# A change to a kernel

A Trainium2 kernel in Tile. Each change is traced through the code before it is run; then its result is given, and at the end why.

## The inputs

From the reference program:

~~~python
kernel_name = 'mk_gnn_resnorm_d1_gnn_r8_608c05'
~~~

The reference program's inputs, by name, type and shape:

~~~text
x: float32 [6250, 256]
src: int32 [200000]
dst: int32 [200000]
L0_gnn_W_gc: float32 [256, 256]
L0_gnn_b_gc: float32 [256]
L0_gnn_W_res: float32 [256, 256]
L0_gnn_b_res: float32 [256]
L0_gnn_Wg: float32 [256, 64]
L0_gnn_bg: float32 [64]
L0_gnn_w1: float32 [64, 256, 512]
L0_gnn_b1: float32 [64, 512]
L0_gnn_w2: float32 [64, 512, 256]
L0_gnn_b2: float32 [64, 256]
L0_gnn_gamma: float32 [256]
L0_gnn_beta: float32 [256]
~~~

## The kernel

This version passes the check below. Parts that the changes do not touch are left out, as marked.

~~~python
from contextlib import ExitStack
import concourse.bass as bass
import concourse.tile as tile
from concourse import mybir
from concourse.bass import ds
from concourse.masks import make_identity
from concourse._compat import with_exitstack
F32 = mybir.dt.float32
F32R = mybir.dt.float32r
BF16 = mybir.dt.bfloat16
FP16 = mybir.dt.float16
I32 = mybir.dt.int32
# ... lines 13 to 20 left out
PSUM = bass.MemoryType.PSUM
# ... lines 22 to 26 left out
N = 6250
# ... lines 28 to 36 left out
NGR = 1568
NGU = -(-NE // 128)
WIN = 128
# ... lines 40 to 44 left out
UNIT = 0.25
UNIT_CODE, CLASS_CODE = 13 << 2, 8 << 2
NU = -(-NT // 3)
# ... lines 48 to 61 left out
LEVELS = 64
def _place(r):
    return r + sum(min(r, h) for h in HAVE), 1 + sum(r < h for h in HAVE), next(s for a, s in SIZES if r < a)
SYNCED = mybir.DependencyInfo(mybir.DependencyClass.Sync, mybir.DependencyReason.DATA)
def _node(g):
    return N * min(1.0, g * 128 / NE) ** 2
def _plan():
    def density(g):
        return NE / (2.0 * (N * max(_node(g), 0.5)) ** 0.5)
    def spread(g, k):
        return _node(g + k) - _node(g) + (4.2 * (128.0 * k) ** 0.5 / density(g + k) if k else 0.0)
    def span(g, k):
        return 1.0 + spread(g, k)
# ... lines 75 to 87 stand in the diff
                    n += 1
                if not fits(g, k, w, n):
                    continue
                n = min(n, (OPENING if g == 0 else SECOND if g < 2 * SECOND else NGU) // k)
# ... lines 92 to 97 left out
        dense.append((g, k, w, n))
# ... lines 99 to 101 left out
    while g < NGU:
        k = 1
        while g + k < NGU and span(g, k + 1) <= WIN:
            k += 1
        gather.append((g, k))
        g += k
    return dense, gather
DENSE, GATHER = _plan()
GD = GATHER[0][0]
ND = len(DENSE)
WMAX = max(c[2] for c in DENSE)
NPM = -(-max(c[3] for c in DENSE) // 8) * 8
# ... lines 114 to 120 stand in the diff
BELOW = [max(0, int(_node(c[0]) - MARGIN) // TP) for c in DENSE]
ABOVE = [NT] + [-(-int(_node(c[0]) + WIN + MARGIN) // TP) for c in GATHER[:-1]]
LOW = [b * TP for b in BELOW] + [0] * len(GATHER)
HIGH = [N] * ND + [a * TP - WIN for a in ABOVE[1:]] + [N]
@with_exitstack
def gnn_moe_kernel(ctx, tc, x_in, x_turned, src, dst, bases, nexts, firsts, parts, lasts, runs, W_gc, b_gc, W_res, b_res, Wg, bg, w1, b1, w2, b2,
                   gamma, beta, out):
    nc = tc.nc
    V, S, G, T = nc.vector, nc.scalar, nc.gpsimd, nc.tensor
    def floor_div(o, v, by):
        V.tensor_scalar(o, v, 1.0 / by, 0.5 / by - 0.5, op0=ALU.mult, op1=ALU.add)
        V.tensor_scalar(o, o, MAGIC, MAGIC, op0=ALU.add, op1=ALU.subtract)
    def node_rows(ap, t0, n):
        return ap[t0 * TP:(t0 + n) * TP, :].rearrange("(t p) d -> p t d", p=TP)
# ... lines 135 to 144 left out
    dram = ctx.enter_context(tc.tile_pool(name="dram", bufs=1, space=DRAM))
# ... lines 146 to 148 left out
    x_dram = dram.tile([N, D], F32, name="x_dram")
    mis_dram = dram.tile([128, NGR], F32, name="mis_dram")
    y_dram = dram.tile([2 * N + 128 * COLS, D], F32, name="y_dram")
    const = ctx.enter_context(tc.tile_pool(name="const", bufs=1))
# ... lines 153 to 155 left out
    G.iota(iota_f, pattern=[[1, 128]], base=0, channel_multiplier=0,
           allow_small_or_imprecise_dtypes=True)
    iota_2 = const.tile([128, max(128, NU * WMAX), 2], BF16, name="iota_2")
    V.tensor_copy(iota_2[:, :128, :], iota_f[:, :, None].to_broadcast([128, 128, 2]))
    for a in range(128, NU * WMAX, 128):
        m = min(128, NU * WMAX - a)
        V.tensor_scalar(iota_2[:, a:a + m, :], iota_f[:, :m, None].to_broadcast([128, m, 2]), float(a), None, op0=ALU.add)
    pidx = const.tile([128, 1], F32, name="pidx")
    G.iota(pidx, pattern=[[0, 1]], base=0, channel_multiplier=1,
           allow_small_or_imprecise_dtypes=True)
# ... lines 166 to 170 left out
    with tc.using_default_side("right"):
        keeping = tc.tile_pool(name="keep", bufs=1)
# ... lines 173 to 180 left out
    with tc.tile_pool(name="edges", bufs=1) as ep, \
            tc.tile_pool(name="ps_s", bufs=1, space=PSUM) as ps_s, \
            tc.tile_pool(name="ps_g", bufs=1, space=PSUM) as ps_g, ExitStack() as later:
        srcg = ep.tile([128, NGR - GD], I32, name="srcg")
        nc.scalar.dma_start(out=srcg, in_=src[:, GD:])
        key = ep.tile([128, NQ * PAIRS], BF16, name="key")
        place_in = ep.tile([128, NQ * PAIRS], U16, name="place_in")
        floor_in = ep.tile([128, TP, 2], U16, name="floor_in")
        keyg = ep.tile([128, NGR - GD], FP16, name="keyg")
# ... lines 190 to 195 left out
        s_out = ep.tile([TP, NT], F32, name="s_out")
        some = ep.tile([1, 1], I32, name="some")
# ... lines 198 to 203 left out
                .to_broadcast([128, n // 2, m, 2])
        def hot_pairs(o, t, c0, n, m):
            V.tensor_tensor(o, pairs(t, c0, n, m),
# ... lines 207 to 213 stand in the diff
            to = p + EARLY_P // 2 if p < KEPT - EARLY_P // 2 else p - KEPT + EARLY_P // 2 if p < KEPT else p
            pair_of[p] = ep.tile([TP, 2, 2 * D], F32R, name=f"h{p}", tag=f"h{to}")
        for p in range(KEPT - EARLY_P // 2):
            new_pair(p)
        quad_of = [ep.tile([128, 4, 2, TP], F32, name=f"x{q}", tag=f"h{KEPT + q}", padded_shape=[128, 4, 2, 128])
# ... lines 219 to 223 left out
        def projected(t0, bank, w):
            to = bank[:TP, :].rearrange("p (u d) -> p u d", u=2)
            for u in range(2):
                for k in range(2):
                    T.matmul(to[:, u, :], quad_of[(t0 + u) // 4][:, (t0 + u) % 4, k, :], w[:, k, :], start=(k == 0), stop=(k == 1))
            return to
# ... lines 230 to 234 left out
        with tc.tile_pool(name="late", bufs=1) as lp, tc.tile_pool(name="both", bufs=2) as bp, \
                tc.tile_pool(name="deg", bufs=1) as dp, tc.tile_pool(name="hot", bufs=2) as hp, \
                tc.tile_pool(name="ps_deg", bufs=1, space=PSUM) as ps_deg, \
                tc.tile_pool(name="ps_a", bufs=2, space=PSUM) as ps_a:
            ones = dp.tile([128, NC], F32, name="ones")
            V.memset(ones, 1.0)
            following = lp.tile([128, NGR], F32, name="following", tag="dst")
            hi = lp.tile([128, NGR], F32, name="hi", tag="b")
            zeros = lp.tile([128, D + 2], F32, name="zeros")
            unfit = lp.tile([128, GD], FP16, name="unfit")
            fit = lp.tile([128, NGR - GD], FP16, name="fit")
            kd_all = dp.tile([128, NQ * PAIRS], FP16, name="kd")
            kd, kc = kd_all[:, :GD], key[:, :GD]
            srcf = dp.tile([128, NGR], F32, name="srcf")
            CG, NOW = 56, 64
            HEAD = 3 * CG
# ... lines 251 to 257 left out
            part = dp.tile([128, 2, ND], F32, name="part")
            G.dma_start(out=part, in_=parts.rearrange("p (k c) -> p k c", k=2))
# ... lines 260 to 276 left out
            past = upmost[:, :NGR - GD]
            rows_w = dp.tile([128, 2, ND], F32, name="rows_w")
            a, wides = 0, []
            for c, (g0, k, w, n) in enumerate(DENSE):
                if c == ND - 1 or DENSE[c + 1][2] != w:
                    G.memset(wide[:, DENSE[a][0]:g0 + k * n], float(w - 1))
                    wides.append((DENSE[a][0], g0 + k * n, w))
                    S.activation(rows_w[:, 0, a:c + 1], ones[:, a:c + 1], AF.Copy, scale=float(w - 1))
                    a = c + 1
            S.activation(rows_w[:, 1, :], rows_w[:, 0, :], AF.Copy, scale=-1.0, bias=float(WIDE - 1))
# ... lines 287 to 292 left out
            if GD % PAIRS:
# ... lines 294 to 308 left out
            code = dp.tile([128, NGR], U16, name="code")
            upper = dp.tile([128, NGR], U16, name="upper")
# ... lines 311 to 332 left out
            steps = dp.tile([128, LEVELS, 2], F32, name="steps")
            G.memset(steps[:, :, 0:1], -32.0)
            for a in range(0, LEVELS, 8):
                G.memset(steps[:, a:a + 8, 1:2], (256.0 if a < LEVELS // 2 else -256.0) / (1 << a // 8 % 4))
            G.memset(steps[:, LEVELS // 2 - 1, 1:2], -2.0)
# ... lines 338 to 345 left out
            def windows():
# ... lines 347 to 356 left out
                V.tensor_tensor(pos, part[:, 0, :], first[:, :ND], ALU.subtract)
                G.tensor_tensor(okc, okc, first[:, :ND], ALU.subtract)
                G.tensor_tensor(okc, okc, rows_w[:, 0, :], ALU.add)
                G.tensor_tensor(part[:, 1, :], part[:, 1, :], part[:, 0, :], ALU.subtract)
            def off_parts():
                V.tensor_tensor(away[:, 0, :], part[:, 1, :], rows_w[:, 0, :], ALU.is_gt)
                V.tensor_scalar(away[:, 1, :], part[:, 1, :], 0.0, None, op0=ALU.is_lt)
# ... lines 364 to 384 left out
            def residual(t0):
                pr = projected(t0, ps_a.tile([128, 512], F32, name="pr"), w_res)
                rx = bp.tile([TP, 2, D], F32, name="rx")
                S.copy(rx, pr)
                node_dma(nc.sync, False, rx, node_rows(r_dram, t0, 2))
# ... lines 390 to 396 stand in the diff
                8: lambda: V.tensor_tensor(kd, dstf[:, :GD], base, ALU.subtract),
                10: lambda: V.scalar_tensor_tensor(kc, kd, 0.0, upmost, op0=ALU.max, op1=ALU.min),
                12: lambda: V.tensor_tensor(unfit, kc, kd, ALU.not_equal),
                16: lambda: S.activation(kd, unfit, AF.Copy, accum_out=nmis[:, 0:1]),
                17: lambda: S.activation(mf[:, :GD], unfit, AF.Copy, scale=-4.0 * FAR, bias=4.0 * FAR),
                18: lambda: V.tensor_scalar(past, keyg, 0.0, None, op0=ALU.is_ge),
                20: lambda: V.scalar_tensor_tensor(fit, keyg, float(WIN), past, op0=ALU.is_lt, op1=ALU.mult),
                21: lambda: S.activation(past, fit, AF.Copy, accum_out=nmis[:, 1:2]),
                22: lambda: S.activation(mf[:, GD:], fit, AF.Copy, scale=FAR),
                24: lambda: G.dma_start(out=mis_dram, in_=mf),
# ... lines 407 to 414 stand in the diff
                V.tensor_tensor(hot_row, pairs(code, c0, CG, LEVELS),
                                floors[:, None, :, :].to_broadcast([128, CG // 2, LEVELS, 2]), ALU.max)
                hot_col = hp.tile([128, CG // 2, NT, 2], BF16, name="hot_col")
                V.tensor_tensor(hot_col, pairs(hi_b, c0, CG, NT),
                                tiles_2[:, None, :, :].to_broadcast([128, CG // 2, NT, 2]), ALU.is_equal)
                bytes_of = hot_row.bitcast(FP8).rearrange("p c m (r b) -> p c m r b", r=2)
                if i == 2:
                    split(HEAD, NGR)
# ... lines 423 to 425 left out
                    V.tensor_scalar(past_1, hi_b[:, :NQ * PAIRS], 2.0 * NU, None, op0=ALU.is_ge)
                    V.scalar_tensor_tensor(third, hi_b[:, :NQ * PAIRS], 4.0 * NU, past_1, op0=ALU.is_ge, op1=ALU.add, saturate=False)
                    class_in = upper.bitcast(BF16)[:, :NQ * PAIRS]
                    V.tensor_scalar(class_in, third, float(CLASS_CODE), float((1 << 8) + UNIT_CODE), op0=ALU.mult, op1=ALU.add)
                    V.scalar_tensor_tensor(place_in, lo_t[:, :NQ * PAIRS], 256.0, class_in, op0=ALU.mult, op1=ALU.add)
                    V.scalar_tensor_tensor(past_1, third, -2.0 * NU, hi_b[:, :NQ * PAIRS], op0=ALU.mult, op1=ALU.add)
                    for g, h, w in wides:
                        S.activation(wide[:, g:h], past_1[:, g:h], AF.Copy, scale=0.5 * w)
# ... lines 434 to 440 left out
                if i == 8:
                    G.tensor_tensor(bsum, bsum, bres, ALU.add)
                if i in masks:
# ... lines 444 to 461 stand in the diff
                    nc.scalar.dma_start(out=z_dram[6272:ACW, :], in_=zeros[:ACW - 6272, :])
                if i % 3 == 2 and 5 <= i <= 23:
                    r = (i - 2) // 3 * 7
# ... lines 465 to 469 left out
                if i == 7:
                    S.activation(keyg[:, NGU - GD:], dstf[:, NGU:], AF.Copy)
                if i == NGR // CG - 1:
# ... lines 473 to 478 left out
            V.tensor_mul(rise[:, 1:, :], rise[:, 1:, :], steps[:, :LEVELS - 1, :])
# ... lines 480 to 487 left out
            V.tensor_scalar_max(s_out, pd, 1.0)
            S.activation(s_out, s_out, AF.Sqrt)
            off_windows()
            V.reciprocal(s_out, s_out)
# ... lines 492 to 508 left out
        def ranked(o, tmp, pick, rk, n):
            first = V.tensor_tensor(tmp, pick, rk[:, :, None, :].to_broadcast([TP, n, 2, E]), ALU.mult).ins
            with nc.allow_low_precision(reason="whole numbers up to 124"):
                V.tensor_reduce(o.rearrange("p j t -> p t j"), tmp, AX.X, ALU.add)
            return first
        def add_to_nodes(res, idx):
            G.indirect_dma_start(out=z_dram[:, :], out_offset=bass.IndirectOffsetOnAxis(ap=idx, axis=0),
# ... lines 516 to 522 stand in the diff
            lo_bufs = [hc.tile([128, PAIRS // 2, 128, 2], U16, name=f"lo{i}", bufs=1) for i in range(3)]
            for lo in lo_bufs:
                G.memset(lo[:, :, TP:, :], 0)
                G.memset(lo[:, :, TP:TP + 1, :], UNIT_CODE)
            after = xs.tile([TP, 2, D + 2], F32, name="z")[:, 0, :TP]
            G.tensor_scalar(after, iota_f[:TP, :TP], -1.0, pidx[:TP], op0=ALU.add, op1=ALU.is_equal)
# ... lines 529 to 541 stand in the diff
            NR = 8
            ring = []
            for i in range(NR):
                r = rp.tile([128, 2 * D + 2], F32R, name=f"r{i}")
                G.memset(f32(r[:, 2 * D:2 * D + 1]), 1.0)
                G.memset(f32(r[:, 2 * D + 1:]), 0.0)
                ring.append(r)
            G.memset(words[1], 0)
# ... lines 550 to 552 left out
            def add_rows(pg, r, hot, first, last):
                T.matmul(pg, hot, r[:, D:], start=first, stop=False)
                T.matmul(pg[:, :D], hot, r[:, :D], start=False, stop=last)
            def rows_of(col, name):
                to = rsp.tile([WIN, WIN], F32, name=name)
                V.tensor_scalar(to, iota_f, shift[:, col:col + 1], None, op0=ALU.is_equal)
                return to
            def sums_done(res, c):
                row = nc.values_load(base_i[0:1, c:c + 1], engines=(SP_E,), min_val=0, max_val=N,
# ... lines 562 to 568 stand in the diff
            def halves(t):
                p = t // 2
                ps = early_p[p // 2][:, p % 2] if p < EARLY_P else projected(t - 1, (banks[1], spare_bank)[p % 2], w_gc)
                scaled = p < EARLY_P and p % 2
# ... lines 573 to 578 stand in the diff
                for u in range(2):
                    if scaled:
                        G.tensor_tensor(rows[u][:, D:], ps[:, u, :], f32(rows[u][:, :D]), ALU.subtract)
                    else:
                        V.scalar_tensor_tensor(rows[u][:, D:], ps[:, u, :], s_out[:, t - 1 + u:t + u],
# ... lines 584 to 586 left out
            def steps_of(p):
                if p not in held_rows:
                    return
                rows = held_rows.pop(p)
                bank = ps_c.tile([128, 512], F32, name="pc")[:TP].rearrange("p (u d) -> p u d", u=2)
                for u in range(2):
                    for k in range(2):
                        T.matmul(bank[:, u, :], back, rows[u][:, k * D:(k + 1) * D], start=(k == 0), stop=(k == 1))
                if p not in pair_of:
                    new_pair(p)
                S.copy(pair_of[p][:, :, :D], bank)
                V.tensor_tensor(pair_of[p][:, :, D:], bank, f32(pair_of[p][:, :, :D]), ALU.subtract)
# ... lines 599 to 617 left out
            groups = [(c, j, i) for c, (g0, k, w, n) in enumerate(DENSE) for j in range(n) for i in range(k)]
            hots, los = {}, {}
            row_sums = cp.tile([NU, WIN], F32R, name="row_sums")
            two = cp.tile([NU, 2], F32R, name="two")
            G.memset(f32(two), 1.0)
            def lo_of(q):
                if q < NQ:
                    lo = lo_bufs[q % 3]
                    V.tensor_tensor(lo[:, :, :TP, :], pairs(place_in, q * PAIRS, PAIRS, TP),
                                    floor_in[:, None, :, :].to_broadcast([128, PAIRS // 2, TP, 2]), ALU.max)
                    los[q] = lo.bitcast(WIDE8).rearrange("p c m (r b) -> p c m r b", r=2)
            def hot_of(q):
                if q < NQ:
                    m = NU * max(DENSE[groups[g][0]][2] for g in range(q * PAIRS, min(q * PAIRS + PAIRS, GD)))
                    hots[q] = hc.tile([128, PAIRS // 2, m, 2], BF16, name="hotk", padded_shape=[128, PAIRS // 2, NU * WMAX, 2])
                    hot_pairs(hots[q], key, q * PAIRS, PAIRS, m)
            making = {1: lo_of, 5: hot_of}
            def put_in(to, pc):
                return S.activation(to, pc, AF.Copy, scale=1.0 / UNIT)
            def apart(c, i, t0, t1):
                b, u = t0 // NU, t0 % NU
# ... lines 639 to 677 stand in the diff
                                              skip_runtime_bounds_check_because="clipped to the window")
                        put = put_in(words[c % 2][:, :, 1:w], pc[:, :, 1:])
                        to, had = words[c % 2][:, :, 0:1], words[(c - 1) % 2][:, :, ds(step, 1)]
# ... lines 681 to 702 stand in the diff
                if t % 12 == 7 and 0 <= 4 * (c - 1) + t // 12 <= YR:
                    zero_rows(4 * (c - 1) + t // 12)
                if t == 1:
                    nc.sync.dma_start(out=row_sums.bitcast(I32), in_=words[c % 2][TP:TP + 1, :, :WIN])
                if t == 24:
                    V.tensor_copy(row_sums, row_sums.bitcast(I32))
                if t == 30:
# ... lines 710 to 712 left out
                    S.activation(live["resd"][:, D:], by, AF.Copy, scale=ok)
# ... lines 714 to 720 left out
            def read_right():
# ... lines 722 to 724 left out
                bank = banks[ND % 2]
                T.transpose(bank[:, :128], whole.to_broadcast([128, 128]), ident)
                T.transpose(bank[:, 128:128 + TP], each.to_broadcast([TP, 128]), ident[:TP, :TP])
                V.tensor_reduce(unread, bank[:, :128], AX.X, ALU.add)
                V.tensor_tensor(unread, bank[:, 128:129], unread, ALU.is_equal)
# ... lines 730 to 748 left out
            def x_load(rows_z, rows_r, n):
                z = xs.tile([TP, 2, D + 2], F32, name="z")
                xr = xs.tile([TP, 2, D], F32, name="xr2")
                node_dma(nc.sync, True, z[:, :n, :], rows_z)
                node_dma(nc.sync, True, xr[:, :n, :], rows_r)
                return z, xr
            def x_make(z, xr, n, rows_x):
                s_in = xs.tile([TP, 2], F32, name="s_in")
                def roots():
                    V.tensor_scalar_max(s_in[:, :n], z[:, :n, D], 1.0)
                    S.activation(s_in[:, :n], s_in[:, :n], AF.Sqrt)
                def biased():
                    V.tensor_tensor(xr[:, :n, :], xr[:, :n, :], bsum[:, None, :].to_broadcast([TP, n, D]), ALU.add)
                    V.reciprocal(s_in[:, :n], s_in[:, :n])
                def scaled(u):
                    V.scalar_tensor_tensor(xr[:, u, :], z[:, u, :D], s_in[:, u:u + 1], xr[:, u, :],
                                           op0=ALU.mult, op1=ALU.add)
                    if u == n - 1:
                        node_dma(nc.sync, False, xr[:, :n, :], rows_x)
                return [roots, biased] + [lambda u=u: scaled(u) for u in range(n)]
            def x_turn(bank, xr, n):
                for u in range(n):
                    for k in range(2):
                        T.transpose(bank[:, (2 * u + k) * TP:(2 * u + k + 1) * TP], xr[:, u, k * 128:(k + 1) * 128],
                                    ident[:TP, :TP])
                xT = xs.tile([128, 4 * TP], F32, name="xT", bufs=1)
                S.copy(xT[:, :2 * n * TP], bank[:, :2 * n * TP])
                return xT
            def x_logits(bank, xT, n):
                for u in range(n):
                    for k in range(2):
                        T.matmul(bank[:TP, u * E:(u + 1) * E], xT[:, (2 * u + k) * TP:(2 * u + k + 1) * TP],
                                 wgate[:, k, :], start=(k == 0), stop=(k == 1))
            def x_top(bank, n, to, toi):
# ... lines 783 to 785 left out
                def biased():
                    V.tensor_tensor(logit[:, :n, :], bank[:TP, :n * E].rearrange("p (t e) -> p t e", t=n),
# ... lines 788 to 794 left out
                def copied():
                    V.tensor_copy(to, best[:, :n, :2])
                    V.tensor_copy(toi, besti[:, :n, :2])
                return [biased, largest, places, copied]
            def x_rank(bank, n, toi, ranks, counted, picks):
# ... lines 800 to 803 left out
                turned = bank[:, 128:128 + n * (TP + 1)].rearrange("p (t c) -> p t c", t=n)
                def cast():
                    V.tensor_copy(eb, toi)
                def multiplied():
                    for j in range(2):
                        T.matmul(bank[:TP, :n * E], below_b, pick[:, :, j, :], start=(j == 0), stop=(j == 1))
                    for u in range(n):
                        T.matmul(turned[:, u, :], pick[:, u].rearrange("p j e -> p (j e)"), ident_1, start=True, stop=True)
                def summed():
                    live["ranked"] = ranked(ranks, tmp, pick, bank[:TP, :n * E].rearrange("p (t e) -> p t e", t=n), n)
                def copied():
                    c = S.copy(counted, turned[:, :, TP]).ins
                    tc.add_manual_dep(c, live["ranked"].name, SYNCED, reason="one bank, one engine at a time")
# ... lines 817 to 819 left out
            def x_next(c):
# ... lines 821 to 828 left out
                    return
                live["x"] = (t0, *x_load(node_rows(z_dram, t0, 2), node_rows(r_dram, t0, 2), 2))
            def x_step(c, t):
# ... lines 832 to 844 stand in the diff
                        live["xT"] = (now[0], x_turn(bank, now[2], 2))
                    if c and (c, t) != (ND - 1, 30):
                        x_next(c)
                if u == logits and "xT" in live:
                    x_logits(bank, live["xT"][1], 2)
                if u == tops[0] and "xT" in live:
                    t0 = live.pop("xT")[0]
                    live["steps"] = x_top(bank, 2, top[:, t0:t0 + 2, :], topi[:, t0:t0 + 2, :])
                    live["at_x"] = t0
                if u in tops and live.get("steps"):
                    live["steps"].pop(0)()
                if u == ranks[0] and "at_x" in live:
                    t0 = live.pop("at_x")
                    live["steps"] = x_rank(bank, 2, topi[:, t0:t0 + 2, :], rank_in[:, :, t0:t0 + 2],
                                           count_in[:, t0:t0 + 2], pick_t[:, t0:t0 + 2, :])
# ... lines 860 to 865 stand in the diff
                made_of = 1
                cuts = [0, 9, NU, NU + 9, 2 * NU, 2 * NU + 8, NT]
                def both(t):
                    if t < NT:
                        halves(t)
                    steps_of(t // 2 - 1)
                for q in range(2):
                    lo_of(q)
                    hot_of(q)
                for _ in range(2):
                    both(made_of)
                    made_of += 2
# ... lines 878 to 886 stand in the diff
                for c in range(1, ND):
                    g0, k, w, n = DENSE[c]
                    for j in range(n):
                        at = 1 + j * 34 // n if c == 1 else NT * (c - 2) + 35 + j * NT // n
                        for g in range(g0 + j * k, g0 + j * k + k):
                            if g % PAIRS == 0 or g == g0:
                                run = todo.setdefault(at, [])
                            run.append(g)
                def spent(c):
                    if c >= ND:
                        return 13.0, 5.0
                    g0, k, w, n = DENSE[c]
                    return 13.9 + n * k * (0.02 + 0.0071 * w), 5.0 + n * (0.19 + k * (0.105 + 0.0089 * w))
                def step_us(c):
                    te, ve = (0.7 * a + 0.3 * b for a, b in zip(spent(c + 1), spent(c + 2)))
                    return max(te / 0.83, ve / 0.78) / NT
                for c in range(ND):
                    for t in range(NT):
                        for g in todo.get(NT * c + t, []):
                            yield 0.0, lambda g=g: count(g)
                        for at, p in ((41, 0), (43, 1), (46, 2), (48, 3), (51, 4), (54, 5)):
                            d = c + 1 if at < NT else c
                            if t == at % NT and 0 < d < ND:
                                yield 0.0, lambda d=d, p=p: apart(d, p, cuts[p], cuts[p + 1])
                        if c == 0 and made_of <= NT + 1:
                            yield 1.4, lambda t=made_of: both(t)
                            made_of += 2
                            if made_of > NT + 1:
                                yield 0.0, begin_rows
# ... lines 916 to 921 stand in the diff
            rows = [(i, g) for i, (g0, k) in reversed(list(enumerate(GATHER))) for g in range(g0, g0 + k)]
            before_rows = next(i for i, (_, run) in enumerate(work) if run is begin_rows)
            lead = sum(us for us, _ in work[:before_rows]) + LEAD
            every = (sum(us for us, _ in work) - lead - 5.0) / len(rows)
            batch = {}
            def hot_rows(n):
                if n >= len(rows):
                    return
                i, g = rows[n]
                m = min(HB, GATHER[i][0] + GATHER[i][1] - g)
                hot = hg.tile([128, HB, WIN], F32R, name="hot")
# ... lines 933 to 939 stand in the diff
                if g == g0:
                    live["pg"] = ps_g.tile([WIN, D + 2], F32, name="pg", padded_shape=[WIN, 512])
                hot, further = batch.pop(n)
                if further is not None:
                    hot_rows(further)
                top = i == len(GATHER) - 1
                add_rows(live["pg"], ring[n % NR], hot, g == g0, top and g == g0 + k - 1)
# ... lines 947 to 963 left out
            for us, run in work:
                run()
                now += us
                while n < len(rows) and now > max(lead + n * every, held):
                    gather(n)
                    n += 1
                    if n < len(rows) and rows[n][0] != rows[n - 1][0]:
                        held = now + HOLD
# ... lines 972 to 977 left out
            ge = later.enter_context(tc.tile_pool(name="gen", bufs=1))
# ... lines 979 to 988 left out
            with tc.For_i(0, n_groups, 1) as gi:
# ... lines 990 to 1004 left out
                pe = ps_c.tile([128, 2, 128], F32, name="pe", tag="pc", padded_shape=[128, 2, 256])
# ... lines 1006 to 1020 left out
                with tc.For_i(0, n_win, 1):
                    at = ge.tile([128, 1], F32, name="at")
# ... lines 1023 to 1027 left out
                    hot = hg.tile([128, WIN], F32R, name="hot_e", tag="hot", padded_shape=[128, HB * WIN])
# ... lines 1029 to 1034 left out
            with tc.For_i(0, NT, 1) as ti:
                def rows_at(ap):
                    return ap[0:N, :].rearrange("(t p) d -> t p d", p=TP)[ds(ti, 1)].rearrange("t p d -> p t d")
                z, xr = x_load(rows_at(z_dram), rows_at(r_dram), 1)
# ... lines 1039 to 1041 left out
                most = ge.tile([TP, 1, 2], F32, name="most")
# ... lines 1043 to 1087 left out
    before = rt.tile([128, NT + 1], F32, name="before")
# ... lines 1089 to 1094 left out
    G.iota(dump, pattern=[[128, COLS]], base=2 * N + 1, channel_multiplier=1,
           allow_small_or_imprecise_dtypes=True)
# ... lines 1097 to 1126 left out
        S.activation(q_p, q, AF.Copy, scale=digit[:, j:j + 1])
# ... lines 1128 to 1140 left out
        for t0, j in UNITS:
# ... lines 1142 to 1156 left out
        V.scalar_tensor_tensor(idp, idf, 0.0, dump, op0=ALU.is_equal, op1=ALU.mult)
# ... lines 1158 to 1172 left out
    def turn(t):
# ... lines 1174 to 1192 left out
    def slots(o, n, ranks):
# ... lines 1194 to 1198 left out
        carry = past[:, :, o:o + n]
        V.tensor_scalar(carry, s, 128.0, None, op0=ALU.is_ge)
# ... lines 1201 to 1215 left out
        t0, j = u
# ... lines 1217 to 1228 left out
    for t0 in range(ta, tb, 2):
# ... lines 1230 to 1244 left out
    for k, (t0, z) in enumerate(zs.items()):
# ... lines 1246 to 1264 left out
        for t0 in range(a, b, 10):
# ... lines 1266 to 1274 left out
        V.max(out=best[:, t, :], in_=logit[:, t, :])
        V.max_index(out=besti[:, t, :], in_max=best[:, t, :], in_values=logit[:, t, :])
# ... lines 1277 to 1309 left out
    V.scalar_tensor_tensor(scr, own_p, own, lower, op0=ALU.is_equal, op1=ALU.mult, accum_out=place)
# ... lines 1311 to 1313 left out
        V.scalar_tensor_tensor(first_b, place, float(h), first_b if k else place, op0=ALU.min, op1=ALU.add)
    first_m = rt.tile([128, 2], BF16, name="first_m")
    V.tensor_scalar(first_m, part_of, first_b, None, op0=ALU.mult)
# ... lines 1317 to 1330 left out
        V.scalar_tensor_tensor(lack, past, float(c), lack if k else blk, op0=ALU.is_ge, op1=ALU.add)
    col = rt.tile([TP, 2, NT], F32, name="col")
    V.scalar_tensor_tensor(col, past, 1.0, blk, op0=ALU.add, op1=ALU.add)
    V.scalar_tensor_tensor(col, lack, float(MOST), col, op0=ALU.is_lt, op1=ALU.mult)
# ... lines 1335 to 1346 left out
    def layer_weights(at, engines=(SP_E,)):
# ... lines 1348 to 1352 left out
    def layer_bias(at, er=None):
# ... lines 1354 to 1399 left out
    V.tensor_scalar(g1, g2, 1.0, None, op0=ALU.add)
# ... lines 1401 to 1426 left out
    with tc.tile_pool(name="ex", bufs=2) as xp, \
            tc.tile_pool(name="ps_t", bufs=1, space=PSUM) as ps_t, \
            tc.tile_pool(name="ps_h", bufs=4, space=PSUM) as ps_h, \
            tc.tile_pool(name="ps_y", bufs=2, space=PSUM) as ps_y:
        written = []
        def free_of_last(w):
            written.append(w)
            if len(written) > AHEAD:
                for u in written[-AHEAD:-1]:
                    tc.declare_no_dep(w, u, reason="different rows of y_dram")
                tc.add_manual_dep(w, written[-AHEAD - 1].name, SYNCED, reason="the fourth write before")
# ... lines 1438 to 1488 left out
            py = ps_y.tile([128, D], F32, name="py")
# ... lines 1490 to 1498 left out
                py = ps_y.tile([128, D], F32, name="py")
# ... lines 1500 to 1510 left out
        def columns(tab, e):
# ... lines 1512 to 1515 left out
        def slotted():
            rows = [rows_in(columns(ids, e), slots_of_turn[e]) for e in range(EARLY)]
            xgTs = [turned_in(rows[0], slots_of_turn[0])]
            for e in range(-1, E):
# ... lines 1520 to 1528 left out
                if e >= 0:
                    alone = turns[e] not in beside and turns[e] not in beside.values()
                    to = columns(dest, e)
# ... lines 1532 to 1566 left out
        with tc.For_i(0, n_left, 1), tc.tile_pool(name="all", bufs=1) as ap:
            with tc.For_i(0, E, 1) as r:
# ... lines 1569 to 1580 left out
                with tc.For_i(0, FULL, 1) as i:
                    idc = xp.tile([128, 1], I32, name="idc")
                    V.tensor_copy(idc, ids8[:, ds(i, 1)])
                    to = xp.tile([128, 1], I32, name="toc")
# ... lines 1585 to 1587 left out
    with tc.tile_pool(name="fin", bufs=1) as fp, tc.tile_pool(name="gat", bufs=7) as gp, \
            tc.tile_pool(name="fl", bufs=2) as fl, \
            tc.tile_pool(name="ps_m", bufs=1, space=PSUM) as ps_m, \
            tc.tile_pool(name="ps_f", bufs=6, space=PSUM) as ps_f, tc.manual_schedule():
# ... lines 1592 to 1597 left out
        for t0 in range(0, NT, 2):
# ... lines 1599 to 1613 left out
                offsets[p] = ps_f.tile([TP, 2, D], F32, name="offset")
# ... lines 1615 to 1624 left out
        scale = fp.tile([TP, D], F32, name="scale")
        V.scalar_tensor_tensor(scale, pv, 1.0 / N, msq, op0=ALU.mult, op1=ALU.subtract)
        V.tensor_scalar(scale, scale, 0.0, BN_EPS, op0=ALU.max, op1=ALU.add)
# ... lines 1628 to 1634 left out
        part = {}
        groups, t0 = [], 0
# ... lines 1637 to 1684 left out
def kernel(**inputs):
# ... lines 1686 to 1692 left out
    def put(name, a):
        arrays[f"in_{name}_dram"] = a
        args.append(nc.dram_tensor(f"in_{name}_dram", a.shape, _mybir.dt.from_np(a.dtype), kind="ExternalInput").ap())
# ... lines 1696 to 1732 left out
~~~

## The check

Each version is built for the chip and then run in the instruction-level simulator with its race detector on. The run must end, and the outputs must be finite and agree with the reference within bounds. A version can fail by a data race, a semaphore race, a deadlock, NaN or inf, wrong values, a read of memory that it has not written, or a refusal by the build. The simulator fills memory that was never written with NaN and refuses most reads of bytes that still belong to an earlier tile. Tile gives a tile its slot at its first write; tiles of one tag take their slots in the order in which the code first writes them, while other ready work may be reordered; a deadlock over slots is found when the kernel is built.

## Change 1, to the kernel above

~~~diff
--- before.py
+++ after.py
@@ -75,13 +75,13 @@
     def fits(g, k, w, n):
         return span(g + (n - 1) * k, k) <= w and spread(g, (n - 1) * k) + 1.0 + w <= WIDE and span(g, n * k) <= WIN
     def cost(k, w, n):
-        te = (13.8 + n * k * (0.027 + 0.0071 * w)) / 0.83
-        ve = (4.0 + n * (0.19 + k * (0.105 + 0.0089 * w))) / 0.8
-        return max(te, ve, (8.5 + n * 0.35) / 0.83)
+        te = (14.2 + n * k * (0.02 + 0.0071 * w)) / 0.83
+        ve = (5.0 + n * (0.19 + k * (0.105 + 0.0089 * w))) / 0.78
+        return max(te, ve, (10.5 + n * (0.15 + w * 0.013)) / 0.75)
     dense, g, us = [], 0, 10.0
     while us < (NGU - g) * 1.45:
         best = None
-        for w in range(2, 11):
+        for w in range(2, 13):
             for k in range(1, 12):
                 n = 1
                 while fits(g, k, w, n + 1):
@@ -114,7 +114,7 @@
 NC = ND + len(GATHER)
 PAIRS = 8
 NQ = -(-GD // PAIRS)
-HOLD = 1.5
+HOLD = 2.5
 LONG = 31
 RUNS = 112
 RUN_COLS = -(-GD // RUNS)
@@ -207,7 +207,7 @@
                             iota_2[:, None, :m, :].to_broadcast([128, n // 2, m, 2]), ALU.is_equal)
         QUADS = -(-NT // 4)
         KEPT = NT // 2 - QUADS
-        EARLY_P = KEPT
+        EARLY_P = KEPT - 2
         early_p = [ep.tile([TP, 2, 2, D], F32, name=f"p{j}", tag=f"h{j}") for j in range(EARLY_P // 2)]
         pair_of = {}
         def new_pair(p):
@@ -390,7 +390,7 @@
             def ahead_of_degrees(p):
                 pr = projected(2 * p, ps_a.tile([128, 512], F32, name="pr"), w_gc)
                 S.copy(early_p[p // 2][:, p % 2], pr)
-            jobs = {-1: range(0, 1), 0: range(1, 4), 2: range(4, EARLY_P - 1), NGR // CG - 2: range(EARLY_P - 1, EARLY_P)}
+            jobs = {0: range(0, 1), 1: range(1, EARLY_P - 2), NGR // CG - 2: range(EARLY_P - 2, EARLY_P)}
             dstf = lp.tile([128, NGR], F32, name="dstf", tag="dst")
             mf = lp.tile([128, NGR], F32, name="mf", tag="b")
             masks = {
@@ -407,8 +407,6 @@
             }
             off = [(S.activation, (keyg[:, g0 - GD:g0 - GD + k], dstf[:, g0:g0 + k], AF.Identity),
                     neg[:, ND + c:ND + c + 1]) for c, (g0, k) in enumerate(GATHER)]
-            for p in jobs[-1]:
-                ahead_of_degrees(p)
             for i in range(NGR // CG):
                 c0 = i * CG
                 hot_row = hp.tile([128, CG // 2, LEVELS, 2], U16, name="hot_row")
@@ -444,18 +442,14 @@
                     masks[i]()
                 if i == 10:
                     placed()
-                if i == 2:
-                    for p in jobs[2]:
-                        ahead_of_degrees(p)
                 for c in range(CG):
                     r = c % 2
                     T.matmul(degp[64 * r:64 * r + NT], hot_col[:, c // 2, :, r],
                              bytes_of[:, c // 2, :, r, :], start=(c0 + c < 2), stop=(c0 + c >= NGR - 2))
                 if 0 < i <= NT // 2:
                     residual(2 * i - 2)
-                if i != 2:
-                    for p in jobs.get(i, ()):
-                        ahead_of_degrees(p)
+                for p in jobs.get(i, ()):
+                    ahead_of_degrees(p)
                 if i == 5:
                     for k in range(2):
                         nc.scalar.dma_start(out=h_dram[N:N + 1, k * D:(k + 1) * D], in_=zeros[0:1, :D])
@@ -516,7 +510,7 @@
                                  in_=res, in_offset=None, compute_op=ALU.add)
         with tc.tile_pool(name="xs", bufs=1) as xs, tc.tile_pool(name="hotg", bufs=2) as hg, \
                 tc.tile_pool(name="res", bufs=1) as rsp, tc.tile_pool(name="rows", bufs=1) as rp, \
-                tc.tile_pool(name="hotc", bufs=3) as hc, tc.tile_pool(name="cnt", bufs=1) as cp, \
+                tc.tile_pool(name="hotc", bufs=2) as hc, tc.tile_pool(name="cnt", bufs=1) as cp, \
                 tc.tile_pool(name="ps_c", bufs=5, space=PSUM) as ps_c:
             words = [cp.tile([128, NU, WIDE], I32, name=f"words{i}") for i in range(2)]
             counts = cp.tile([TP, NT, WIN], F32R, name="counts")
@@ -529,13 +523,8 @@
             HB = 4
             back = hg.tile([128, HB, WIN], F32R, name="hot")[:TP, 0, :TP]
             G.tensor_tensor(back, ident[:TP, :TP], after, ALU.subtract)
-            for p in range(1, EARLY_P, 2):
-                for u in range(2):
-                    one = early_p[p // 2][:, 1, u, :]
-                    G.tensor_scalar(one, one, s_out[:, 2 * p + u:2 * p + u + 1], None, op0=ALU.mult)
-                if p == 1:
-                    for clear, a, b in ((V, 0, 9), (G, 9, NU)):
-                        clear.memset(words[0][:, a:b, :], 0)
+            for clear, a, b in ((V, 0, 9), (G, 9, NU)):
+                clear.memset(words[0][:, a:b, :], 0)
             read_sums = cp.tile([TP, 6 * ND], F32, name="read_sums")
             all_sums = cp.tile([WIN, ND], F32, name="all_sums")
             unread = ep.tile([128, 1], F32, name="unread")
@@ -562,7 +551,7 @@
                                      skip_runtime_bounds_check_because="at most N")
                 nc.sync.dma_start(out=z_dram[ds(row, WIN), :], in_=res)
             ends_met = {}
-            live = {"carry": []}
+            live = {}
             stages = [counts.rearrange("p t w -> p (t w)")[:, i * 2 * D:(i + 1) * 2 * D] for i in range(NT * WIN // (2 * D))]
             stages += [r[:TP, :2 * D] for r in ring]
             held_rows = {}
@@ -573,6 +562,7 @@
                 rows = held_rows[t // 2] = [stages[(u - NT) % len(stages)] for u in (t - 1, t)]
                 for u in range(2):
                     if scaled:
+                        S.activation(ps[:, u, :], ps[:, u, :], AF.Copy, scale=s_out[:, t - 1 + u:t + u])
                         S.copy(rows[u][:, :D], ps[:, u, :])
                     else:
                         S.activation(rows[u][:, :D], ps[:, u, :], AF.Copy, scale=s_out[:, t - 1 + u:t + u])
@@ -639,39 +629,45 @@
                 each = words[c % 2].bitcast(U8).rearrange("p u (w f) -> p u w f", f=4)
                 S.activation(counts[:, t0:t1, :], each[:TP, u:u + t1 - t0, :WIN, b], AF.Copy,
                              accum_out=read_sums[:, 6 * c + i:6 * c + i + 1])
+            def most_of(c):
+                return min(3, 512 // (NU * DENSE[c][2]))
+            ended, to_copy, to_add = [], [], []
+            adds_of, puts_of = [[] for _ in DENSE], [[] for _ in DENSE]
             def count(g):
                 c, j, i = groups[g]
                 g0, k, w, n = DENSE[c]
                 r = g % PAIRS
                 if i == 0:
-                    if j == 0:
-                        live["adds"], live["carry"], live["puts"], live["ended"] = [], [], [], []
-                    most = most_of(c)
-                    if j % most == 0:
+                    if j % most_of(c) == 0:
                         live["bank"] = ps_c.tile([128, 512], F32, name="pc")
-                    live["pc"] = live["bank"][:, j % most * NU * w:(j % most + 1) * NU * w]
+                    live["pc"] = live["bank"][:, j % most_of(c) * NU * w:(j % most_of(c) + 1) * NU * w]
                 T.matmul(live["pc"], los[g // PAIRS][:, r // 2, :, r % 2, 0], hots[g // PAIRS][:, r // 2, :NU * w, r % 2],
                          start=(i == 0), stop=(i == k - 1))
                 if i == k - 1:
+                    ended.append((j, live["pc"].rearrange("p (u w) -> p u w", w=w)))
+                    if j % most_of(c) == most_of(c) - 1 or j == n - 1:
+                        to_copy.append((c, ended[:]))
+                        ended.clear()
+                if r in making:
+                    making[r](g // PAIRS + 2)
+            def further():
+                if to_add:
+                    added(*to_add.pop(0))
+                if to_copy:
+                    copied_in(*to_copy.pop(0))
+            def finished():
+                while to_add or to_copy:
+                    further()
+            def copied_in(c, parts):
+                w, bank = DENSE[c][2], []
+                for j, pc in parts:
                     if j % 8 == 0:
                         _, live["at"] = nc.values_load_multi_w_load_instructions(
                             places[c:c + 1, j:j + 8], engines=(ACT_E, DVE_E), min_val=0, max_val=WIDE - w,
                             skip_runtime_bounds_check_because="clipped to what the window leaves")
-                    live["ended"].append((j, live["at"][j % 8], live["pc"].rearrange("p (u w) -> p u w", w=w)))
-                    if j % most_of(c) == most_of(c) - 1 or j == n - 1:
-                        copied_in(c)
-                if r in making:
-                    making[r](g // PAIRS + 2)
-                if i == k - 1 and j == n - 1:
-                    carried(0)
-            def most_of(c):
-                return min(3, 512 // (NU * DENSE[c][2]))
-            def copied_in(c):
-                w, bank = DENSE[c][2], []
-                carried(1)
-                for j, at, pc in live["ended"]:
+                    at = live["at"][j % 8]
                     if c == 0 and j == 0:
-                        live["puts"].append(put_in(words[0][:, :, :w], pc).ins)
+                        puts_of[c].append(put_in(words[0][:, :, :w], pc).ins)
                         continue
                     if j == 0:
                         step = nc.values_load(step_i[0:1, c:c + 1], engines=(DVE_E,), min_val=0, max_val=WIN - 1,
@@ -681,22 +677,19 @@
                     else:
                         put = put_in(words[c % 2][:, :, 1:][:, :, ds(at, w - 1)], pc[:, :, 1:])
                         to = had = words[c % 2][:, :, ds(at, 1)]
-                    for a in live["adds"]:
+                    for a in adds_of[c]:
                         tc.declare_no_dep(put.ins, a, reason="other columns of the window, another bank")
                     bank.append((to, pc[:, :, 0:1], had))
-                    live["puts"].append(put.ins)
-                live["carry"].append((bank, len(live["puts"])))
-                live["ended"] = []
-            def carried(but):
-                while len(live["carry"]) > but:
-                    bank, upto = live["carry"].pop(0)
-                    for to, more, had in bank:
-                        add = V.scalar_tensor_tensor(to, more, 1.0 / UNIT, had, op0=ALU.mult, op1=ALU.add).ins
-                        tc.add_manual_dep(add, live["puts"][upto - 1].name, SYNCED,
-                                          reason="its bank, and the column of the part in front")
-                        for a in live["puts"][upto:]:
-                            tc.declare_no_dep(add, a, reason="columns behind it, another bank")
-                        live["adds"].append(add)
+                    puts_of[c].append(put.ins)
+                to_add.append((c, bank, len(puts_of[c])))
+            def added(c, bank, upto):
+                for to, more, had in bank:
+                    add = V.scalar_tensor_tensor(to, more, 1.0 / UNIT, had, op0=ALU.mult, op1=ALU.add).ins
+                    tc.add_manual_dep(add, puts_of[c][upto - 1].name, SYNCED,
+                                      reason="its bank, and the column of the part in front")
+                    for a in puts_of[c][upto:]:
+                        tc.declare_no_dep(add, a, reason="columns behind it, another bank")
+                    adds_of[c].append(add)
             def multiply(c, t):
                 sm, ok = banks[c % 2], okc[:, c:c + 1]
                 T.matmul(sm, counts[:, t, :], hrow(t), start=(t == 0), stop=(t == NT - 1))
@@ -832,13 +825,10 @@
                 bank = banks[(c + 1) % 2]
                 twice = c >= ND - 2
                 u = (t - 4) % 20 if twice else t - 4
-                makes, turn, logits, tops, ranks = ((0, 2, 4, 5), 6, 9, (10, 11, 12, 13), (14, 14, 15, 17, 19)) if twice else \
-                    ((0, 2, 4, 6), 11, 20, (23, 25, 26, 27), (28, 29, 32, 36, 39))
-                if u == 0 and "x" in live:
-                    t0, z, xr = live["x"]
-                    live["steps"] = x_make(z, xr, 2, node_rows(x_dram, t0, 2))
-                if u in makes and live.get("steps"):
-                    live["steps"].pop(0)()
+                root, makes, turn, logits, tops, ranks = (18, (0, 2, 3), 6, 9, (10, 11, 12, 13), (14, 14, 15, 17, 19)) \
+                    if twice else (39, (0, 2, 4), 10, 19, (22, 24, 25, 26), (27, 28, 30, 33, 36))
+                if u in makes and live.get("makes"):
+                    live["makes"].pop(0)()
                 if u == turn:
                     now = live.pop("x", None)
                     if now:
@@ -860,6 +850,10 @@
                 for _ in range(ranks.count(u)):
                     if live.get("steps"):
                         live["steps"].pop(0)()
+                if u == root and "x" in live:
+                    t0, z, xr = live["x"]
+                    live["makes"] = x_make(z, xr, 2, node_rows(x_dram, t0, 2))
+                    live["makes"].pop(0)()
             def begin_rows():
                 first_rows()
             def dense():
@@ -878,9 +872,11 @@
                 g, n = 0, DENSE[0][1] * DENSE[0][3]
                 for g in range(n):
                     yield 0.3, lambda g=g: count(g)
+                    yield 0.0, further
                     if g % 2 and made_of < NT:
                         yield 1.4, lambda t=made_of: both(t)
                         made_of += 2
+                yield 0.0, finished
                 for p in range(6):
                     yield 0.0, lambda p=p: apart(0, p, cuts[p], cuts[p + 1])
                 todo = {}
@@ -916,6 +912,9 @@
                         if c == 0 and t == 45:
                             yield 0.0, lambda: left_edges()
                         yield step_us(c), lambda c=c, t=t: multiply(c, t)
+                        if t == 40:
+                            yield 0.0, finished
+                        yield 0.0, further
                         if 4 <= t < 44:
                             yield 0.0, lambda c=c, t=t: x_step(c, t)
             work = list(dense())
@@ -933,7 +932,7 @@
                 V.tensor_tensor(hot[:, :m, :], keyg[:, g - GD:g - GD + m, None].to_broadcast([128, m, WIN]),
                                 iota_f[:, None, :].to_broadcast([128, m, WIN]), ALU.is_equal)
                 for u in range(m):
-                    batch[n + u] = (hot[:, u, :], n + m if u == 0 else None)
+                    batch[n + u] = (hot[:, u, :], n + m if u == min(2, m - 1) else None)
             def gather(n):
                 i, g = rows[n]
                 g0, k = GATHER[i]
~~~

### Trace

1. The hunks, in order.
   - `cost` gets new constants, and `w` runs to 12. This moves DENSE, GD, ND, WMAX, and the sizes of `iota_2` and `hotk`.
   - HOLD 1.5 to 2.5: emission pacing only.
   - EARLY_P = KEPT-2: tags h0 to h11, `early_p` and `pair_of`.
   - `jobs` is redistributed, and the -1 and 2 call sites go.
   - `hotc` bufs 3 to 2: tag `hotk`.
   - The G scaling of odd early pairs goes; `words[0]` is still cleared.
   - `halves` scales on ScalarE in place.
   - `count`, `copied_in` and `carried` become the queues `to_copy` and `to_add` with `further` and `finished`.
   - `x_step` gets new positions and a `makes` list.
   - `dense` yields `further` and `finished`.
   - The next `hot_rows` is made at `u == min(2, m - 1)`.

2. Plan and widths. The names fit NT=50, TP=125, so NU=17. At w=12 a part has 204 columns, and `512 // (NU * w)` gives 2 parts, 408 fp32 columns, inside one 2 KiB bank. At w=10 it is 3 parts, 510 columns. `iota_2` must hold 0..203 in BF16, exact below 256; its loop at a=128 takes m=76. `hotk` is padded by WMAX: 4*204*2*2 = 3264 bytes, twice 6528, against 3*2720 = 8160 before. `places` loads stay inside NPM, which is rounded to 8 over the new DENSE.

3. Does the opening window still cover the aliased stages? `halves` writes `stages[(u - NT) % 20]`, where the first 12 alias `counts`. So tiles up to u=41 have to be emitted before `apart(0, ...)`. Two calls come first, then one per odd g, and `steps_of` reads a pair one call later, so roughly 40 opening groups are needed. The opening is capped by `OPENING`, whose value is left out, as is the line that picks the best plan. This stays a residual risk.

4. Early tiles. KEPT = 25-13 = 12, so EARLY_P = 10. `early_p` holds h0..h4. `new_pair` gives p=0..6 the tags h5..h11 and p=7..11 the tags h0..h4; p>=12 keeps h12 and up, which are the quads. `range(KEPT - EARLY_P // 2)` is 0..6, in agreement. Pair 7 writes h0 after pairs 0 and 1 were read. Pair 11 writes h4 after 8 and 9. Pair 17 takes h17, quad 5, which pairs 10 and 11 now read in `halves`, well before. Pair 24 takes quad 12 after `halves(49)`.

5. Are all ten early pairs projected? `jobs` gives 0, then 1..7, then 8..9 at i=26. The loop reaches 27, so every half of `early_p` is written. Their quads 0..4 are still whole then, since `pair_of[12]` comes later.

6. Scaling. For odd p<10, `S.activation(ps[:, u, :], ps[:, u, :], AF.Copy, scale=s_out[...])` runs on an SBUF tile with a [TP,1] scale. The copy to `rows` and the GpSimd subtraction follow, and Tile tracks each read. The scale index `t - 1 + u` equals 2p+u, as in the removed loop. GpSimd touches no PSUM, because for these pairs `ps` is `early_p`. The `words[0]` memsets cover 0..9 and 9..NU.

7. `hotk` with two slots. `hot_of(0)` and `hot_of(1)` take both. At g=5 `hot_of(2)` is issued while the matmuls of g=6 and 7 still have to read `hots[0]`. Does this close a cycle? The write of `hots[2]` waits for those matmuls. They need `los[0]`, `hots[0]` and a `ps_c` bank, none of which comes from `hots[2]`. VectorE work behind it (adds that free banks, `hot_rows` for gathers) could block in strict code order. Under Tile scheduling, other ready work may pass the blocked write. `tc.manual_schedule()` is printed only on the last block; lines 173 to 180 are left out. With the scheduler choosing, no slot cycle is found.

8. Queues. A bank of parts enters `to_copy` on its last matmul. `further` emits the adds of bank k, then the puts of bank k+1. For k the slice `puts_of[c][upto:]` is then empty. The put of k+1 is released from the adds of k. It writes columns from at+1 on, and `at` does not fall from part to part, so add k's column is not in it. The add waits for `puts_of[c][upto - 1]`, the last ScalarE read of its bank, so ScalarE and VectorE do not meet in one bank.

9. Register values: with 3 parts per bank, bank (6,7,8) uses the old `live["at"]` for 6 and 7 and reloads at 8, inside the loop, in order. FIFO order keeps the first load of c+1 behind the last part of c. Adds hold their slices as values built earlier, as `carry` held them.

10. Does every put precede `apart`? For c>=2 the count positions end at t=34 of c-1 (35 + (n-1)*50//n is below 85). For c=1 the largest is 34. `finished` runs after t=40, and `apart(d, 0)` comes at t=41. Window 0 has its own `finished` before `apart(0)`. Words of c+2 are put from t=35 of c on, after `apart(c, 5)` at t=4. The j=0 add of c+1 reads `words[c % 2]` behind all adds of c.

11. Bank backlog: one `further` per t drains one bank. Even 17 banks fall over 50 steps, and readers of a full bank need no later matmul. Five slots do not lock.

12. `x_step`: `x_make` returns four pieces. Root takes one, at u=39 (t=43, inside `4 <= t < 44`) or 18; `makes` takes three at 0,2,4 or 0,2,3, before turn at 10 or 6. `x` is loaded at the turn, after the old tiles were read. Top pieces go at 22..26 and rank pieces at 27..36, four and five positions as before. At t=30 of the last window no `x_next` runs, so the last root finds no `x`.

13. Bank of `x_step`: the turn moves from t=15 to 14, while the `twice` form already turns at t=10. Hence the earlier position asks no earlier read of the previous sums than is already met.

14. `hot_rows`: for m=4 the next batch is made at u=2, for m=1 at 0, for 2 at 1, for 3 at 2. Each batch carries exactly one trigger, before its successor's first pop. The local `further` in `gather` does not shadow the function seen by `dense`.

15. Weighing: no certain fault shows in the printed lines. The riskiest new access is `hots[q + 2]` written into the slot of `hots[q]`, closed by the slot being given at the first write, after the reads at `r` 6 and 7. Next come the unseen opening size and any unseen strict order. The forecast is a pass; the likeliest failure otherwise would be a deadlock.

Verdict before the run: it passes the check (chance of passing: 72 in 100).

### Result

The version deadlocked.

~~~text
DeadlockException: Deadlock detected!
Tile hotk_6010 (needed by I-6011, InstTensorTensor from kernel.py::206) is waiting for a slot of tag 'hotk' (without tag= or offset=, a tile's tag is its name) of pool 'hotc' (bufs=2); all of that tag's slots are held by hotk_5875, hotk_5935.
If the tiles on a line above must be live at the same time, raise bufs= for their tag or give some of them another tag.
  line 1728, in kernel: with _tile.TileContext(nc) as tc:
~~~

## Trying a fix

Step 7 found the cycle but let scheduling dissolve it. hotk_6010, line 206's write at r == 5, waits while hotk_5875 and hotk_5935 hold both slots of `hotc`; r 6 and 7 still read the older. Making it at r == 7 follows those reads and keeps bufs=2.

~~~diff
--- before.py
+++ after.py
@@ -622,5 +622,5 @@
                     hots[q] = hc.tile([128, PAIRS // 2, m, 2], BF16, name="hotk", padded_shape=[128, PAIRS // 2, NU * WMAX, 2])
                     hot_pairs(hots[q], key, q * PAIRS, PAIRS, m)
-            making = {1: lo_of, 5: hot_of}
+            making = {1: lo_of, 7: hot_of}
             def put_in(to, pc):
                 return S.activation(to, pc, AF.Copy, scale=1.0 / UNIT)
~~~

`count` emits its matmul before `making[r]`, so at r == 7 every reader of `hots[q]` stands in front of the write of `hots[q + 2]`, and `hots[q + 1]` already exists. No SBUF is added. The ring of three `lo` buffers keeps its distance. The remaining risk is a hidden second deadlock over the five `ps_c` banks, since `further` now drains them only between work items, or a race in the new queues. A pass is more likely than not. Chance of passing: 77 in 100.

The patched version passed the check.

The run confirms that placing the request behind the matmul of r=7 removes the deadlock, and that no second one over `ps_c` was hidden. It was not run on a chip. The patch cures the fault and keeps `bufs=2`. With two slots the tile of q+2 has to wait for the matmuls of r=6 and 7 wherever its request stands, so the patch itself gives up nothing; the building beside those matmuls went with the third slot. "Step 7 found the cycle" is too strong: it asked about one and ended with "no slot cycle is found".

## Why change 1 failed

A new tile of a tag is sure of its slot by code order only when the last reads of the tile that holds the slot are written before the new tile's first write; otherwise those reads have to be brought forward past it. In `count` the matmul is written before `making[r]`, so at r=7 the tiles of q+1 and q+2 are the two alive. Before the change the third slot of `hotc` covered the request at r=5. What kept the last two reads from passing the blocked write is not shown.

On a chip. The build stops while the instructions are being ordered, so no program exists and nothing reaches a chip.

The trace in hindsight. Step 7 listed the facts of its place correctly, then closed on "Under Tile scheduling, other ready work may pass the blocked write". That other work may be reordered does not promise that the reads which free the slot get through. Step 7 even sketched a route, VectorE adds and `hot_rows` behind the blocked write, but weighed it only for the first request, `hots[2]`. The spacing of the ids suggests that the stop came at a later one: between the opening `hot_of(0)` and `hot_of(1)` stands only `lo_of(1)`.

Step 15 closed the riskiest access with "after the reads at `r` 6 and 7", which takes for granted what had to be shown: in the failing version the write is coded before those reads, so the slot is given after them only if they get past it, and only the patched version puts the write behind them. Step 13 also closed weakly, on another branch already turning at t=10; no order of accesses to that bank was shown. The recounts of steps 4 and 10 hold.

To carry over. When `bufs` of a tag is lowered, count the tiles whose reads are still to be written at each new request. If that count plus the new tile exceeds `bufs` and the freeing reads may need work that stands behind the blocked write, treat a deadlock as the forecast and do not rely on the scheduler to bring those reads forward.
